# Token pooling, windowed attention, two expert layers and a gated scan layer

A Trainium2 kernel in raw Bass, and a series of changes to it. Each change is traced through the code, then its result is given.

The kernel pools windows of eight frames into 1024 tokens of width 256, then runs an attention layer with eight gated experts, a gated scan-and-attention layer, and a second attention layer with eight Gelu experts. Five hand-written streams (sync, tensor, scalar, vector, gpsimd) run in parallel and meet only through semaphores. Expert weights stream into two slots of `big`; the DMAs raise `gu_loaded` or `up_loaded`, and TensorE hands slots back through `expert_used` or `up_used`. On TensorE, ScalarE and VectorE the expert loops are `Fori` loops of `E // 2` = 4 iterations whose wait thresholds are computed from `it`. Where VectorE or ScalarE reads its own earlier result, `link` usually puts an increment on the producer and waits for it on `dve_step` or `act_step`.

## The inputs

The reference program's inputs, by name, type and shape:

~~~text
x: float32 [64, 125, 256]
L0_tok_q: float32 [4, 256]
L0_tok_Wk: float32 [256, 256]
L0_tok_Wv: float32 [256, 256]
L0_attn_W_w: float32 [768, 256]
L0_attn_W_b: float32 [768]
L0_attn_proj_w: float32 [256, 256]
L0_attn_proj_b: float32 [256]
L0_attn_ln_g: float32 [256]
L0_attn_ln_b: float32 [256]
L0_attn_rpb: float32 [1023, 16]
L0_ffn_ln_gamma: float32 [256]
L0_ffn_ln_beta: float32 [256]
L0_ffn_router_w: float32 [256, 8]
L0_ffn_gate_up_w: float32 [8, 256, 2048]
L0_ffn_down_w: float32 [8, 1024, 256]
L0_ffn_shared_gate_up_w: float32 [256, 512]
L0_ffn_shared_down_w: float32 [256, 256]
L1_attn_norm_w: float32 [256]
L1_attn_v_w: float32 [256, 256]
L1_attn_v_b: float32 [256]
L1_attn_mx_w: float32 [896, 256]
L1_attn_mx_b: float32 [896]
L1_attn_h_w: float32 [256, 256]
L1_attn_h_b: float32 [256]
L1_attn_gamma: float32 [2, 128]
L1_attn_beta: float32 [2, 128]
L1_attn_alpha_rb: float32 [1, 128]
L1_attn_beta_rb: float32 [1, 128]
L1_attn_xproj_w: float32 [48, 256]
L1_attn_dt_w: float32 [256, 16]
L1_attn_dt_b: float32 [256]
L1_attn_A_log: float32 [256, 16]
L1_attn_D_p: float32 [256]
L1_ffn_ln1_g: float32 [256]
L1_ffn_ln1_b: float32 [256]
L1_ffn_ln2_g: float32 [256]
L1_ffn_ln2_b: float32 [256]
L1_ffn_w_qkv: float32 [256, 768]
L1_ffn_w_o: float32 [256, 256]
L1_ffn_w_gate: float32 [256, 8]
L1_ffn_w1: float32 [8, 256, 1024]
L1_ffn_b1: float32 [8, 1024]
L1_ffn_w2: float32 [8, 1024, 256]
L1_ffn_b2: float32 [8, 256]
~~~

## The kernel

This version passes the check below. Parts that the changes do not touch are left out, as marked.

~~~python
from contextlib import ExitStack
import numpy as np
import concourse.bass as bass
from concourse import mybir
F32 = mybir.dt.float32
U32 = mybir.dt.uint32
ALU = mybir.AluOpType
ACT = mybir.ActivationFunctionType
AX = mybir.AxisListType
P = 128
D = 256
KD = D // P
CLIPS, FRAMES, WIN = 64, 125, 8
S = 16
TOK = CLIPS * S
T = TOK // P
HALF = TOK // 2
HT = T // 2
POOL_HEADS = 4
H, HD = 16, 16
G = 4
E = 8
F = 1024
FB = F // P
FS = 256
Z = 128
NS = 16
DTR = 16
EPS = 1e-5
NEG = -1e30
def layout(sizes):
    at, out = 0, {}
    for name, n in sizes:
        out[name] = (at, at + n)
        at += n
    return out, at
TOK_PACK, TOK_N = layout([("wk", KD * D), ("q", KD * POOL_HEADS), ("wv", KD * D), ("ident", P)])
# ... lines 38 to 41 left out
GA_PACK, GA_N = layout([
# ... lines 43 to 48 left out
ROW_PACK, ROW_N = layout([
    ("one", P), ("wv", D), ("wo", D), ("v", D), ("u", D), ("hx", D), ("h", D)])
def tower(nc, x, tok_w, l0_w, ga_w, l1_w, rows_w, moe0_gu, moe0_dn, moe1_up, moe1_dn, out, stop=99):
    ctx = ExitStack()
    with ctx:
        def sb(name, cols, rows=P, dt=F32):
            return ctx.enter_context(nc.sbuf_tensor(name, [rows, cols], dt))
        def sem(name):
            return ctx.enter_context(nc.semaphore(name))
        big = sb("big", T * WIN * D)
        tok_c = sb("tok_c", TOK_N)
        l0_c = sb("l0_c", L0_N)
        ga_c = sb("ga_c", GA_N)
        row_c = sb("row_c", ROW_N, rows=32)
        h_ = sb("h_rows", T * D)
# ... lines 64 to 74 left out
        smx = sb("smx", 2 * H)
        ssum = sb("ssum", 2 * H)
        tsc = sb("tsc", 2 * WIN * POOL_HEADS)
        tmx = sb("tmx", 2 * POOL_HEADS)
        tsum = sb("tsum", 2 * POOL_HEADS)
        wbar = sb("wbar", 2 * WIN)
        qk = sb("qk", KD * POOL_HEADS)
        lg = sb("lg", T * E)
        top = sb("top", T * 8)
        idx = sb("idx", T * 8, dt=U32)
        idf = sb("idf", T * 2)
        wgt = sb("wgt", T * 3)
        comb = sb("comb", T * E)
        comb2 = sb("comb2", T * E)
        avec = sb("avec", KD * NS)
        eb_now = sb("eb_now", 2 * FB)
        rot = sb("rot", 4 * S)
        def rows3(a):
            return a[:, 0:T * D].rearrange("p (t d) -> p t d", t=T)
        h, xh, ya, v, ub = rows3(h_), rows3(xh_), rows3(ya_), rows3(v_), rows3(ub_)
        xc = xc_[:, :].rearrange("p (k n) -> p k n", k=KD)
        frames = big[:, :].rearrange("p (t w d) -> p t w d", t=T, w=WIN)
        tail = 12288
        assert tail == 2 * (KD * 2 * F + FB * D)
        gu_w = big[:, 0:2 * KD * 2 * F].rearrange("p (b k f) -> p b k f", b=2, k=KD)
        up_w = big[:, 0:2 * KD * F].rearrange("p (b k f) -> p b k f", b=2, k=KD)
        dn_w = big[:, 2 * KD * 2 * F:tail].rearrange("p (b f d) -> p b f d", b=2, f=FB)
        gclip = big[:, tail:tail + 1024].rearrange("p (b n) -> p b n", b=2)
        gact = big[:, tail + 1024:tail + 2048].rearrange("p (b n) -> p b n", b=2)
        hid = big[:, tail + 2048:tail + 3072].rearrange("p (b n) -> p b n", b=2)
        sc = big[:, tail:tail + 1024].rearrange("p (b h c) -> p b h c", b=2, c=32)
# ... lines 106 to 132 left out
        xd = sb("xd", TOK, rows=48)
        def part(tensor, where, name, k=None, rows=P):
            a, b = where[name]
            ap = tensor[0:rows, a:b]
            return ap.rearrange("p (k n) -> p k n", k=k) if k else ap
        ident = part(tok_c, TOK_PACK, "ident")
        w0 = {n: part(l0_c, L0_PACK, n, k) for n, k in (
            ("wq", KD), ("wk", KD), ("wv", KD), ("wo", KD), ("bq", None), ("bk", None), ("mask32", None),
            ("ln_g", None), ("ln_b", None), ("gamma", None), ("beta", None), ("router", KD), ("sgu", KD),
            ("sdn", FS // P), ("iota", None))}
        rel = part(l0_c, L0_PACK, "rel").rearrange("p (h c) -> p h c", c=32)
        w1 = {n: part(l0_c, L1_PACK, n, k) for n, k in (
            ("wq", KD), ("wk", KD), ("wv", KD), ("wo", KD), ("g1", None), ("b1", None), ("g2", None),
            ("b2", None), ("router", KD), ("eb1", E))}
        eb2 = part(l0_c, L1_PACK, "eb2", rows=32)
        ga = {n: part(ga_c, GA_PACK, n, k) for n, k in (
            ("norm", None), ("v", KD), ("mx", KD), ("mxb", None), ("h", KD), ("xproj", KD), ("A", None),
            ("D", None), ("dtb", None), ("gamma", None), ("beta", None), ("cos", None), ("sin", None),
            ("al", None), ("als", None), ("be", None), ("bes", None), ("mask", None))}
        dtw = part(ga_c, GA_PACK, "dt", rows=DTR)
        row = {n: part(row_c, ROW_PACK, n, rows=32) for n in ROW_PACK}
        mask32 = sb("mask32", 32)
        iota = sb("iota", E)
        ps = ctx.enter_context(nc.psum_tensor("ps", [P, 8, 512], F32))
        w_tok, w_l0, w_ga, w_l1 = sem("w_tok"), sem("w_l0"), sem("w_ga"), sem("w_l1")
        x_in = [sem(f"x_in{t}") for t in range(T)]
        out_done = sem("out_done")
# ... lines 160 to 164 left out
        tok_out, h_ready, tok_score_taken = sem("tok_out"), sem("h_ready"), sem("tok_score_taken")
        var_ready, rstd_ready, normed, turned, cols_ready = (sem(n) for n in ("var_ready", "rstd_ready", "normed", "turned", "cols_ready"))
        qv_filled, qv_taken, k_filled, k_taken = (sem(n) for n in ("qv_filled", "qv_taken", "k_filled", "k_taken"))
        scored, shifted, exped, probs_ready = (sem(n) for n in ("scored", "shifted", "exped", "probs_ready"))
        score_taken = sem("score_taken")
        mixed, mix_copied, mix_turned, mixT_copied, projected, resid_ready = (
            sem(n) for n in ("mixed", "mix_copied", "mix_turned", "mixT_copied", "projected", "resid_ready"))
        routed, top_diff, top_exp, comb_ready = (sem(n) for n in ("routed", "top_diff", "top_exp", "comb_ready"))
        sh_filled, sh_clipped, sh_act, sh_hid, sh_down, sh_added = (
            sem(n) for n in ("sh_filled", "sh_clipped", "sh_act", "sh_hid", "sh_down", "sh_added"))
        gu_loaded = [sem(f"gu_loaded{b}") for b in range(2)]
        expert_used = sem("expert_used")
        gu_filled, clipped, silued, hid_ready, down_filled, combined = (
            sem(n) for n in ("gu_filled", "clipped", "silued", "hid_ready", "down_filled", "combined"))
        up_loaded = [sem(f"up_loaded{b}") for b in range(2)]
        up_used, eb_copied = sem("up_used"), sem("eb_copied")
        up_filled, gelued, down1_filled, combined1 = (sem(n) for n in ("up_filled", "gelued", "down1_filled", "combined1"))
        comb_turned, comb_copied, bias_filled, bias_added = (
            sem(n) for n in ("comb_turned", "comb_copied", "bias_filled", "bias_added"))
        gv_filled, gv_done, xd_filled, xd_copied = (sem(n) for n in ("gv_filled", "gv_done", "xd_filled", "xd_copied"))
        dt_filled, dt_abs, dt_log, dt_relu, dtu_ready, a_exp, a_ready = (
            sem(n) for n in ("dt_filled", "dt_abs", "dt_log", "dt_relu", "dtu_ready", "a_exp", "a_ready"))
        b_spread, c_spread, decay, b_used, c_used, scanned, y_summed = (
            sem(n) for n in ("b_spread", "c_spread", "decay", "b_used", "c_used", "scanned", "y_summed"))
        y_ready, mx_ready, zr_filled, zr_done, qk_cols, u_filled, u_done = (
            sem(n) for n in ("y_ready", "mx_ready", "zr_filled", "zr_done", "qk_cols", "u_filled", "u_done"))
        rot_ready, rot_filled, gbias_ready = sem("rot_ready"), sem("rot_filled"), sem("gbias_ready")
        g_scored, g_shifted, g_exped, g_probs, g_turned, g_copied = (
            sem(n) for n in ("g_scored", "g_shifted", "g_exped", "g_probs", "g_turned", "g_copied"))
        g_mixed, g_gated, g_out, g_silu, g_done = (sem(n) for n in ("g_mixed", "g_gated", "g_out", "g_silu", "g_done"))
        block = ctx.enter_context(nc.Block())
        NORM_SCALE = {1: (w0["gamma"], w0["beta"]), 2: (ga["norm"], None), 3: (w1["g1"], w1["b1"]), 4: (w1["g2"], w1["b2"])}
        @block.sync
        def _(sp):
            sp.dma_start(tok_c[:, :], tok_w).then_inc(w_tok, 16)
            for t in range(T):
                sp.dma_start(frames[:, t], x[t].rearrange("p (w d) -> p w d", w=WIN)).then_inc(x_in[t], 16)
            if stop >= 1:
                sp.dma_start(l0_c[:, :], l0_w).then_inc(w_l0, 16)
                sp.dma_start(row_c[:, :], rows_w).then_inc(w_l0, 16)
                sp.dma_start(ga_c[:, :], ga_w).then_inc(w_ga, 16)
            if stop >= 2:
                sp.wait_ge(tok_pooled, T)
                for b in range(2):
                    sp.dma_start(gu_w[:, b], moe0_gu[b]).then_inc(gu_loaded[b], 16)
                    sp.dma_start(dn_w[:, b], moe0_dn[b]).then_inc(gu_loaded[b], 16)
                with sp.Fori(1, E // 2) as i:
                    for b in range(2):
                        sp.wait_ge(expert_used, i * 2 + (b - 1))
                        sp.dma_start(gu_w[:, b], moe0_gu[bass.ds(i * 2 + b, 1)].rearrange("o p k f -> p (o k) f")).then_inc(gu_loaded[b], 16)
                        sp.dma_start(dn_w[:, b], moe0_dn[bass.ds(i * 2 + b, 1)].rearrange("o p f d -> p (o f) d")).then_inc(gu_loaded[b], 16)
            if stop >= 4:
                sp.wait_ge(sh_added, T)
                sp.dma_start(l0_c[:, 0:L1_N], l1_w).then_inc(w_l1, 16)
            if stop >= 5:
                for b in range(2):
                    sp.wait_ge(expert_used, E - 1 + b)
                    sp.wait_ge(expert_used, E)
                    sp.dma_start(up_w[:, b], moe1_up[b]).then_inc(up_loaded[b], 16)
                    sp.dma_start(dn_w[:, b], moe1_dn[b]).then_inc(up_loaded[b], 16)
                with sp.Fori(1, E // 2) as i:
                    for b in range(2):
                        sp.wait_ge(up_used, i * 2 + (b - 1))
                        sp.dma_start(up_w[:, b], moe1_up[bass.ds(i * 2 + b, 1)].rearrange("o p k f -> p (o k) f")).then_inc(up_loaded[b], 16)
                        sp.dma_start(dn_w[:, b], moe1_dn[bass.ds(i * 2 + b, 1)].rearrange("o p f d -> p (o f) d")).then_inc(up_loaded[b], 16)
            done = {0: (h_ready, T), 1: (h_ready, 2 * T), 2: (combined, E * T), 3: (g_done, T), 4: (h_ready, 3 * T), 5: (combined1, E * T)}[min(stop, 5)]
            sp.wait_ge(*done)
            sp.dma_start(out.rearrange("(t p) d -> p t d", p=P), h).then_inc(out_done, 16)
            sp.wait_ge(out_done, 16)
        @block.tensor
        def _(pe):
            def mm(o, a, b, start, stop_, **kw):
                return nc.tensor.matmul(o, a, b, start=start, stop=stop_, **kw)
            def turn_cols(n):
                src = xh if n == 0 else ya
                for half in range(2):
                    pe.wait_ge(normed, n * T + HT * (half + 1))
                    for k in range(KD):
                        for i in range(HT):
                            last = nc.tensor.transpose(ps[:, 2 * half + k, P * i:P * i + P],
                                                       src[:, HT * half + i, P * k:P * k + P], ident)
                        last.then_inc(turned, 1)
            def project(n, w, bias):
                jd, ja = n * 16, n * 8
                for half in range(2):
# ... lines 250 to 264 left out
                    for t in range(HT * half, HT * half + HT):
# ... lines 266 to 272 left out
                        jd += 1
            def attend(n, w, bias):
                pe.wait_ge(qv_taken, 16 * (n + 1))
                pe.wait_ge(k_taken, 8 * (n + 1))
                b0 = n * T
                def scores(t):
                    if t >= 1:
                        pe.wait_ge(score_taken, b0 + t)
                    for m in range(G):
                        for g in range(G):
                            for j in range(G):
                                tok = slice(P * t + 32 * g, P * t + 32 * g + 32)
                                c = 32 * m
                                last = mm(ps[32 * g:32 * g + 32, j, c:c + 32], qc[32 * j:32 * j + 32, m, tok],
                                          kc[32 * j:32 * j + 32, m, tok], True, True)
                    last.then_inc(scored, 1)
                def mix(t):
                    pe.wait_ge(probs_ready, b0 + t + 1)
                    if t >= 2:
                        pe.wait_ge(mix_copied, b0 + t - 1)
                    for hh in range(H):
                        for g in range(G):
                            c = HD * hh
                            q = slice(32 * g, 32 * g + 32)
                            last = mm(ps[q, 4 + t % 2, c:c + HD], pT[q, t % 2, (hh % G) * G + hh // G, :],
                                      v[q, t, HD * hh:HD * hh + HD], True, True)
                    last.then_inc(mixed, 1)
                def turn_mix(t):
                    pe.wait_ge(mix_copied, b0 + t + 1)
                    if t >= 1:
                        pe.wait_ge(mixT_copied, b0 + t)
                    for k in range(KD):
                        last = nc.tensor.transpose(ps[:, 6, P * k:P * k + P], ya[:, t, P * k:P * k + P], ident)
                    last.then_inc(mix_turned, 1)
                def out_proj(t):
                    pe.wait_ge(mixT_copied, b0 + t + 1)
                    if t >= 1:
                        pe.wait_ge(resid_ready, b0 + t)
                    o = ps[:, 7, 0:D]
                    for k in range(KD):
                        last = mm(o, oT[:, t % 2, k, :], w["wo"][:, k, :], k == 0, k == 1 and not bias)
                    if bias:
                        last = mm(o, row["one"], row["wo"], False, True)
                    last.then_inc(projected, 1)
# ... lines 317 to 325 left out
            def route(n, w):
                pe.wait_ge(cols_ready, (1, 4)[n] * 4 + 4)
                for t in range(T):
                    for k in range(KD):
                        last = mm(ps[:, 4, E * t:E * t + E], xc[:, k, P * t:P * t + P], w["router"][:, k, :], k == 0, k == 1)
                last.then_inc(routed, 1)
# ... lines 332 to 386 left out
            for half in range(2):
# ... lines 388 to 399 left out
                for fb in range(FS // P):
                    pe.wait_ge(sh_hid, 2 * half + fb + 1)
                    if half == 0 and fb == 0:
                        pe.wait_ge(comb_ready, 1)
# ... lines 404 to 409 left out
            with pe.Fori(0, E // 2) as it:
                NB = 2 * 2 * FB
                def hidden(s):
# ... lines 413 to 416 left out
                    if s >= 2:
                        pe.wait_ge(hid_ready, it * NB + pe_free)
                    tok = slice(HALF * half, HALF * half + HALF)
                    for part_, bank in ((0, s % 2), (1, 2 + s % 2)):
# ... lines 421 to 424 left out
                def down(s):
                    b, half, fb = s // (2 * FB), s // FB % 2, s % FB
                    pe.wait_ge(hid_ready, it * NB + (s + 1))
                    if fb == 0:
                        unit = s // FB
# ... lines 430 to 435 left out
                    if fb == FB - 1:
                        last.then_inc(down_filled, 1)
                        if half == 1:
                            pe.wait_ge(down_filled, it * 4 + (s // FB + 1))
                            pe.sem_inc(expert_used, 1)
                for s in range(NB):
# ... lines 442 to 448 left out
            turn_cols(2)
            pe.wait_ge(w_ga, 16)
            pe.wait_ge(cols_ready, 12)
            for half in range(2):
# ... lines 453 to 460 left out
            for t in range(T):
# ... lines 462 to 464 left out
                for k in range(KD):
                    mm(o, xc[:, k, P * t:P * t + P], ga["v"][:, k, :], k == 0, False)
                mm(o, row["one"], row["v"], False, True).then_inc(gv_filled, 1)
            pe.wait_ge(gv_done, T)
            def sum_states(n):
                for dk in range(KD):
                    pe.wait_ge(c_used, KD * n + dk + 1)
                    for half in range(2):
                        last = mm(ps[:, 2 * dk + half, :], ident, hC[:, dk, HALF * half:HALF * half + HALF],
                                  n == 0, n == NS - 1, skip_group_check=True)
                    last.then_inc(y_summed, 1)
# ... lines 476 to 501 left out
            for t in range(T):
# ... lines 503 to 505 left out
                for k in range(KD):
                    mm(o, mxT[:, k, P * t:P * t + P], ga["mx"][:, k, 0:D], k == 0, False)
                mm(o, row["one"], row["u"], False, True).then_inc(u_filled, 1)
            pe.wait_ge(qk_cols, 2)
            pe.wait_ge(zr_done, 6)
# ... lines 511 to 564 left out
            with pe.Fori(0, E // 2) as it:
                NB = 2 * 2 * FB
                def hidden1(s):
                    b, half, fb = s // (2 * FB), s // FB % 2, s % FB
                    if s % (2 * FB) == 0:
                        pe.wait_ge(up_loaded[b], it * 32 + 32)
                    if s >= 2:
                        pe.wait_ge(gelued, it * NB + (s - 1))
                    tok = slice(HALF * half, HALF * half + HALF)
                    for k in range(KD):
                        last = mm(ps[:, s % 2, :], up_w[:, b, k, P * fb:P * fb + P], xc[:, k, tok], k == 0, k == 1)
                    last.then_inc(up_filled, 1)
                def down1(s):
                    b, half, fb = s // (2 * FB), s // FB % 2, s % FB
                    pe.wait_ge(gelued, it * NB + (s + 1))
                    if fb == 0:
                        unit = s // FB
# ... lines 582 to 587 left out
                    if fb == FB - 1:
                        last.then_inc(down1_filled, 1)
                        if half == 1:
                            pe.wait_ge(down1_filled, it * 4 + (s // FB + 1))
                            pe.sem_inc(up_used, 1)
                for s in range(NB):
# ... lines 594 to 599 left out
        def _(act):
            steps = [0]
            def link(ins):
                steps[0] += 1
                ins.then_inc(act_step, 1)
                act.wait_ge(act_step, steps[0])
            def take_cols(n):
                for half in range(2):
                    for k in range(KD):
                        act.wait_ge(turned, n * 4 + 2 * half + k + 1)
                        o = xc[:, k, HALF * half:HALF * half + HALF]
                        if n == 0:
                            a = nc.scalar.copy(o, ps[:, 2 * half + k, :])
                        else:
                            g, b = NORM_SCALE[n]
                            a = nc.scalar.activation(o, ps[:, 2 * half + k, :], ACT.Identity, scale=g[:, k:k + 1],
                                                     bias=0.0 if b is None else b[:, k:k + 1])
                        a.then_inc(cols_ready, 1)
            def attend(n, w, bias):
                b0 = n * T
                for j in range(2 * G):
                    half, m = j // G, j % G
                    act.wait_ge(k_filled, n * 8 + j + 1)
                    nc.scalar.activation(kc[:, m, HALF * half:HALF * half + HALF], ps[:, 6 + j % 2, :], ACT.Identity,
                                         bias=w["bk"][:, m:m + 1] if bias else 0.0).then_inc(k_taken, 1)
                for i in range(T + 2):
                    if i < T:
                        act.wait_ge(shifted, b0 + i + 1)
                        nc.scalar.activation(sc[:, i % 2], sc[:, i % 2], ACT.Exp).then_inc(exped, 1)
                    if 1 <= i <= T:
                        t = i - 1
                        act.wait_ge(mixed, b0 + t + 1)
                        nc.scalar.copy(ya[:, t, :], ps[:, 4 + t % 2, 0:D]).then_inc(mix_copied, 1)
                    if i >= 2:
                        t = i - 2
                        act.wait_ge(mix_turned, b0 + t + 1)
                        if t >= 2:
                            act.wait_ge(projected, b0 + t - 1)
                        nc.scalar.copy(oT[:, t % 2].rearrange("p k n -> p (k n)"), ps[:, 6, 0:D]).then_inc(mixT_copied, 1)
            def route(n):
                act.wait_ge(top_diff, n + 1)
                nc.scalar.activation(wgt[:, 0:T], wgt[:, 2 * T:3 * T], ACT.Exp).then_inc(top_exp, 1)
            for t in range(T + 1):
                if t < T:
                    for b in range(4):
                        act.wait_ge(xw_turned, 4 * t + b + 1)
                        if t >= 2 and b == 0:
                            act.wait_ge(tok_scored, t - 1)
                        nc.scalar.copy(xwT[:, t % 2, 4 * b:4 * b + 4].rearrange("p w n -> p (w n)"), ps[:, b, :]).then_inc(xw_copied, 1)
                if t >= 1:
                    i = t - 1
                    act.wait_ge(pool_turned, i + 1)
                    if i >= 2:
                        act.wait_ge(tok_out, i - 1)
                    nc.scalar.copy(plT[:, i % 2].rearrange("p k n -> p (k n)"), ps[:, 5, 0:D]).then_inc(pool_copied, 1)
                if t < T:
                    act.wait_ge(tok_shift, t + 1)
# ... lines 657 to 665 left out
            route(0)
            for n in range(4):
                act.wait_ge(sh_clipped, n + 1)
                nc.scalar.activation(gact[:, n % 2], gclip[:, n % 2], ACT.Silu).then_inc(sh_act, 1)
            act.wait_ge(sh_hid, 4)
            with act.Fori(0, E // 2) as it:
                NB = 4 * FB
                for s in range(NB):
                    act.wait_ge(clipped, it * NB + (s + 1))
                    if s >= 2:
                        act.wait_ge(hid_ready, it * NB + (s - 1))
                    nc.scalar.activation(gact[:, s % 2], gclip[:, s % 2], ACT.Silu).then_inc(silued, 1)
                act.wait_ge(hid_ready, it * NB + NB)
            if stop < 3:
                return
            act.wait_ge(w_ga, 16)
            take_cols(2)
            for half in range(2):
                act.wait_ge(xd_filled, half + 1)
                nc.scalar.copy(xd[:, HALF * half:HALF * half + HALF], ps[0:48, 6 + half, :]).then_inc(xd_copied, 1)
            for j in range(4):
                act.wait_ge(dt_filled, j + 1)
                last = nc.scalar.activation(fm[:, HALF * j:HALF * j + HALF], ps[:, j, :], ACT.Abs, bias=ga["dtb"][:, j // 2:j // 2 + 1])
                last.then_inc(dt_abs, 1)
            act.wait_ge(dt_abs, 4)
            link(nc.scalar.activation(fm[:, 0:2 * TOK], fm[:, 0:2 * TOK], ACT.Exp, scale=-1.0))
            nc.scalar.activation(fm[:, 2 * TOK:4 * TOK], fm[:, 0:2 * TOK], ACT.Ln, bias=1.0).then_inc(dt_log, 1)
            nc.scalar.activation(avec[:, :], ga["A"], ACT.Exp).then_inc(a_exp, 1)
            for t in range(T):
                act.wait_ge(gv_filled, t + 1)
                nc.scalar.activation(v[:, t, :], ps[:, 4 + t % 2, 0:D], ACT.Silu).then_inc(gv_done, 1)
# ... lines 697 to 707 left out
            for j in range(6):
                m, half = j // 2, j % 2
                act.wait_ge(zr_filled, j + 1)
                tok = slice(HALF * half, HALF * half + HALF)
                o = zT[:, tok] if m == 0 else rT[:, m - 1, tok]
                nc.scalar.activation(o, ps[:, 6 + j % 2, :], ACT.Silu, bias=ga["mxb"][:, m:m + 1]).then_inc(zr_done, 1)
            for t in range(T):
                act.wait_ge(u_filled, t + 1)
                nc.scalar.activation(ub[:, t, :], ps[:, 4 + t % 2, 0:D], ACT.Sigmoid).then_inc(u_done, 1)
            for i in range(T + 3):
                if i < T:
                    act.wait_ge(g_shifted, i + 1)
                    nc.scalar.activation(gsc[:, i % 2], gsc[:, i % 2], ACT.Exp, bias=smx[:, i % 2:i % 2 + 1],
                                         accum_out=ssum[:, i % 2:i % 2 + 1]).then_inc(g_exped, 1)
                if 1 <= i <= T:
                    t = i - 1
                    act.wait_ge(g_turned, t + 1)
                    if t >= 2:
                        act.wait_ge(g_mixed, t - 1)
                    nc.scalar.copy(gpT[:, t % 2], ps[:, 2 + t % 2, 0:P]).then_inc(g_copied, 1)
                if i >= 3:
                    t = i - 3
                    act.wait_ge(g_out, t + 1)
                    if t >= 2:
                        act.wait_ge(g_done, t - 1)
                    nc.scalar.activation(ghh[:, t % 2], ps[:, 6 + t % 2, 0:D], ACT.Silu).then_inc(g_silu, 1)
            if stop < 4:
                return
            act.wait_ge(w_l1, 16)
            take_cols(3)
            attend(1, w1, False)
            if stop < 5:
                return
            take_cols(4)
            route(1)
            with act.Fori(0, E // 2) as it:
                NB = 4 * FB
                nc.scalar.copy(eb_now[:, :], w1["eb1"].rearrange("p e f -> p (e f)")[:, bass.ds(it * (2 * FB), 2 * FB)]).then_inc(eb_copied, 1)
                act.wait_ge(eb_copied, it + 1)
                for s in range(NB):
                    b, half, fb = s // (2 * FB), s // FB % 2, s % FB
                    act.wait_ge(up_filled, it * NB + (s + 1))
                    nc.scalar.activation(hid[:, s % 2], ps[:, s % 2, :], ACT.Gelu_apprx_tanh,
                                         bias=eb_now[:, b * FB + fb:b * FB + fb + 1]).then_inc(gelued, 1)
                act.wait_ge(gelued, it * NB + NB)
        @block.gpsimd
        def _(pool):
            nc.gpsimd.memset(neghalf[:, :], -0.5).then_inc(consts, 1)
            pool.wait_ge(consts, 1)
            for n in range(6 if stop >= 5 else (0, 2, 3, 4, 5)[stop]):
                pool.wait_ge(var_ready, n + 1)
                nc.gpsimd.tensor_tensor(rs[:, :], ve[:, :], neghalf[:, :], ALU.pow).then_inc(rstd_ready, 1)
        @block.vector
        def _(dve):
            steps = [0]
            def link(ins):
                steps[0] += 1
                ins.then_inc(dve_step, 1)
                dve.wait_ge(dve_step, steps[0])
            mv3 = mv[:, :].rearrange("p (t c) -> p t c", c=2)
# ... lines 768 to 770 left out
            def rstd(src):
                for t in range(T):
                    last = nc.vector.bn_stats(stat3[:, t, :], src[:, t, :])
                link(last)
                for t in range(T):
                    last = nc.vector.bn_aggr(mv3[:, t, :], stat3[:, t, :])
                link(last)
                nc.vector.tensor_scalar(ve3[:, 0, :], mv3[:, :, 1], EPS, None, ALU.add)
                norms[0] += 1
                nc.vector.tensor_scalar(ve3[:, 1, :], mv3[:, :, 1], 1.0 + EPS, EPS * EPS, ALU.mult, ALU.add).then_inc(var_ready, 1)
                dve.wait_ge(rstd_ready, norms[0])
            def norm_to(o, src, which, signal=None):
                for t in range(T):
                    last = nc.vector.tensor_scalar(o[:, t, :], src[:, t, :], mv3[:, t, 0:1], rs[:, T * which + t:T * which + t + 1],
                                                   ALU.subtract, ALU.mult)
                    if signal:
                        last.then_inc(signal, 1)
                if not signal:
                    link(last)
            def attend(n, w, bias):
                b0 = n * T
                jd = n * 16
                scale = 1.0 / 16 if bias else HD ** -0.5
                for half in range(2):
                    for m in range(G):
                        dve.wait_ge(qv_filled, jd + 1)
                        nc.vector.tensor_scalar(qc[:, m, HALF * half:HALF * half + HALF], ps[:, 4 + jd % 2, :],
                                                w["bq"][:, m:m + 1] if bias else 0.0, scale, ALU.add, ALU.mult).then_inc(qv_taken, 1)
                        jd += 1
                    for t in range(HT * half, HT * half + HT):
# ... lines 801 to 805 left out
                for i in range(T + 3):
                    if i < T:
                        t = i
                        dve.wait_ge(scored, b0 + t + 1)
                        add = (rel.rearrange("p (j m) c -> p j m c", j=G) if bias
                               else mask32[:, :].unsqueeze(1).unsqueeze(1).to_broadcast([P, G, G, 32]))
                        nc.vector.tensor_tensor(sc[:, t % 2].rearrange("p (j m) c -> p j m c", j=G),
                                                ps[:, 0:G, 0:P].rearrange("p j (m c) -> p j m c", m=G), add, ALU.add).then_inc(score_taken, 1)
# ... lines 814 to 826 left out
                            dve.wait_ge(mixed, b0 + t - 1)
                        nc.vector.transpose(pT[:, t % 2].rearrange("p h c -> p (h c)"), sc[:, t % 2].rearrange("p h c -> p (h c)")).then_inc(probs_ready, 1)
                    if i >= 3:
                        t = i - 3
                        dve.wait_ge(projected, b0 + t + 1)
                        nc.vector.tensor_tensor(ub[:, t, :], ps[:, 7, 0:D], xh[:, t, :], ALU.add).then_inc(resid_ready, 1)
                dve.wait_ge(resid_ready, b0 + T)
            def route(n):
                dve.wait_ge(routed, n + 1)
                link(nc.vector.tensor_copy(lg[:, :], ps[:, 4, 0:T * E]))
                for t in range(T):
                    last = nc.vector.max(top[:, 8 * t:8 * t + 8], lg[:, E * t:E * t + E])
                link(last)
                for t in range(T):
                    last = nc.vector.max_index(idx[:, 8 * t:8 * t + 8], top[:, 8 * t:8 * t + 8], lg[:, E * t:E * t + E])
                link(last)
                top3 = top[:, :].rearrange("p (t c) -> p t c", c=8)
                idx3 = idx[:, :].rearrange("p (t c) -> p t c", c=8)
                id3 = idf[:, :].rearrange("p (c t) -> p c t", c=2)
                w3 = wgt[:, :].rearrange("p (c t) -> p c t", c=3)
                nc.vector.tensor_tensor(w3[:, 2, :], top3[:, :, 1], top3[:, :, 0], ALU.subtract).then_inc(top_diff, 1)
                nc.vector.tensor_copy(id3[:, 0, :], idx3[:, :, 0])
                link(nc.vector.tensor_copy(id3[:, 1, :], idx3[:, :, 1]))
                dve.wait_ge(top_exp, n + 1)
                link(nc.vector.tensor_scalar(w3[:, 1, :], w3[:, 0, :], 1.0, None, ALU.add))
                link(nc.vector.reciprocal(w3[:, 1, :], w3[:, 1, :]))
                link(nc.vector.tensor_tensor(w3[:, 2, :], w3[:, 0, :], w3[:, 1, :], ALU.mult))
                c3 = comb[:, :].rearrange("p (t e) -> p t e", e=E)
                d3 = comb2[:, :].rearrange("p (t e) -> p t e", e=E)
                io = iota[:, :].unsqueeze(1).to_broadcast([P, T, E])
                nc.vector.tensor_tensor(c3, io, id3[:, 0, :].unsqueeze(2).to_broadcast([P, T, E]), ALU.is_equal)
                link(nc.vector.tensor_tensor(d3, io, id3[:, 1, :].unsqueeze(2).to_broadcast([P, T, E]), ALU.is_equal))
                nc.vector.tensor_tensor(c3, c3, w3[:, 1, :].unsqueeze(2).to_broadcast([P, T, E]), ALU.mult)
                link(nc.vector.tensor_tensor(d3, d3, w3[:, 2, :].unsqueeze(2).to_broadcast([P, T, E]), ALU.mult))
                nc.vector.tensor_tensor(c3, c3, d3, ALU.add).then_inc(comb_ready, 1)
                dve.wait_ge(comb_ready, n + 1)
            dve.wait_ge(qk_sum, 1)
            nc.vector.tensor_copy(qk[:, :], ps[:, 7, 0:KD * POOL_HEADS]).then_inc(qk_ready, 1)
            for i in range(T + 1):
                if i >= 1:
# ... lines 867 to 874 left out
                    link(nc.vector.tensor_reduce(wb, a, AX.X, ALU.add))
                    link(nc.vector.tensor_scalar(wb, wb, 1.0 / POOL_HEADS, None, ALU.mult))
                    dve.wait_ge(x_in[t], 16)
                    if t >= 2:
                        dve.wait_ge(pool_turned, t - 1)
                    o = pooled[:, t % 2, :]
                    link(nc.vector.tensor_scalar(o, frames[:, t, 0, :], wb[:, 0:1], None, ALU.mult))
                    for w in range(1, WIN):
                        last = nc.vector.scalar_tensor_tensor(o, frames[:, t, w, :], wb[:, w:w + 1], o, ALU.mult, ALU.add)
# ... lines 884 to 923 left out
            def gate_times_up(n, filled, clip_, acted, ready):
                def clip():
                    nc.vector.tensor_scalar(gclip[:, n % 2], ps[:, n % 2, :], -10.0, 10.0, ALU.max, ALU.min).then_inc(clip_, 1)
                def mult():
                    nc.vector.tensor_tensor(hid[:, n % 2], gact[:, n % 2], ps[:, 2 + n % 2, :], ALU.mult).then_inc(ready, 1)
                return clip, mult
# ... lines 930 to 941 left out
            with dve.Fori(0, E // 2) as it:
                NB = 4 * FB
                def combine(unit):
                    b, half = unit // 2, unit % 2
                    dve.wait_ge(down_filled, it * 4 + (unit + 1))
                    for i in range(HT):
                        t = HT * half + i
                        if unit >= 2:
                            dve.wait_ge(combined, it * 4 * HT + HT * (unit - 1))
                        nc.vector.scalar_tensor_tensor(h[:, t, :], ps[:, 4 + t // 2, D * (t % 2):D * (t % 2) + D],
                                                       comb[:, bass.ds(it * 2 + (E * t + b), 1)], h[:, t, :],
                                                       ALU.mult, ALU.add).then_inc(combined, 1)
                for s in range(NB + 1):
                    if s < NB:
                        clip, mult = gate_times_up(s, gu_filled, clipped, silued, hid_ready)
                        dve.wait_ge(gu_filled, it * NB + (s + 1))
                        if s >= 2:
                            dve.wait_ge(silued, it * NB + (s - 1))
                        clip()
                    if s >= 1:
                        p = s - 1
                        _, mult = gate_times_up(p, gu_filled, clipped, silued, hid_ready)
                        dve.wait_ge(silued, it * NB + (p + 1))
                        mult()
                    if s >= FB and s % FB == 2:
                        combine(s // FB - 1)
                combine(3)
                dve.wait_ge(combined, it * 4 * HT + 4 * HT)
            if stop < 3:
                return
            rstd(h)
            norm_to(xh, h, 0)
            norm_to(ya, h, 1, normed)
            dve.wait_ge(w_ga, 16)
            for j, (a, b) in enumerate((("al", "als"), ("be", "bes"))):
                link(nc.vector.tensor_scalar(rot[:, 0:S], ga["cos"], ga[a], None, ALU.mult))
                link(nc.vector.scalar_tensor_tensor(rot[:, S:2 * S], ga["sin"], ga[b], rot[:, 0:S], ALU.mult, ALU.add))
                o = (rot_a, rot_b)[j].rearrange("p (b s) -> p b s", s=S)
                nc.vector.tensor_copy(o, rot[:, S:2 * S].unsqueeze(1).to_broadcast([P, P // S, S])).then_inc(rot_ready, 1)
# ... lines 981 to 992 left out
            dve.wait_ge(a_exp, 1)
            nc.vector.tensor_scalar(avec[:, :], avec[:, :], -1.0, None, ALU.mult).then_inc(a_ready, 1)
            for n in range(NS):
                dve.wait_ge(b_spread, n + 1)
# ... lines 997 to 1019 left out
            for i in range(T + 4):
# ... lines 1021 to 1025 left out
                if 1 <= i <= T:
# ... lines 1027 to 1029 left out
                    link(nc.vector.reciprocal(sm, sm))
                    nc.vector.tensor_scalar(gsc[:, t % 2], gsc[:, t % 2], sm, None, ALU.mult).then_inc(g_probs, 1)
                if 2 <= i <= T + 1:
                    t = i - 2
# ... lines 1034 to 1078 left out
STOP = 99
def kernel(**inp):
# ... lines 1081 to 1084 left out
    def blocks(w):
        k, n = w.shape
        return w.reshape(k // P, P, n).transpose(1, 0, 2).reshape(P, -1)
    def per_feature(b):
        return b.reshape(-1, P).T
    def everywhere(b):
        return np.broadcast_to(b, (P, b.shape[-1]))
    def padded_heads(w):
        w = w.reshape(w.shape[0], H, HD)
        out = np.zeros((w.shape[0], H, 32), f32)
        out[:, :, :HD] = w
        return out.reshape(w.shape[0], H * 32)
    def on_rows(w, rows=P):
        out = np.zeros((rows, w.shape[1]), f32)
        out[:w.shape[0]] = w
        return out
    def pack(parts, where, n, rows=P):
        out = np.zeros((rows, n), f32)
        for name, (s, e) in where.items():
            out[:, s:e] = parts[name]
        return out
# ... lines 1106 to 1156 left out
    def expert_blocks(w3):
        e, k, n = w3.shape
        return np.ascontiguousarray(w3.reshape(e, k // P, P, n).transpose(0, 2, 1, 3))
# ... lines 1160 to 1164 left out
    args = [nc.dram_tensor(n, v_.shape, F32, kind="ExternalInput").ap() for n, v_ in arrays.items()]
    out = nc.dram_tensor("out", (TOK, D), F32, kind="ExternalOutput").ap()
# ... lines 1167 to 1170 left out
~~~

## The check

Each version is built for the chip and then run in the instruction-level simulator with its race detector on. The run must end, and the outputs must be finite and agree with the reference within bounds. A version can fail by a data race (a PSUM bank conflict among them), a semaphore race, a deadlock, NaN or inf, wrong values, a read of memory that it has not written, or a refusal by the build. The simulator fills memory that was never written with NaN and refuses most reads of bytes that still belong to an earlier tile.

## Change 1, to the kernel above

~~~diff
--- before.py
+++ after.py
@@ -839,7 +839,6 @@
                 link(last)
                 for t in range(T):
                     last = nc.vector.max_index(idx[:, 8 * t:8 * t + 8], top[:, 8 * t:8 * t + 8], lg[:, E * t:E * t + E])
-                link(last)
                 top3 = top[:, :].rearrange("p (t c) -> p t c", c=8)
                 idx3 = idx[:, :].rearrange("p (t c) -> p t c", c=8)
                 id3 = idf[:, :].rearrange("p (c t) -> p c t", c=2)
~~~

The change removes the `link(last)` that followed the `max_index` loop in `route`, leaving the `top_diff` subtraction between that loop and the copies into `id3`. Two things are to be checked: whether every `max_index` write to `idx` is complete before the `tensor_copy` instructions read `idx3`, and whether the later `link` waits on `dve_step` still match the increments issued.

`T` is 8, so the loop issues eight `max_index` instructions, each writing eight columns of `idx`, and none of them now carries an increment. The subtraction behind them signals `top_diff`, on which ScalarE waits and VectorE does not. `nc.vector.tensor_copy(id3[:, 0, :], idx3[:, :, 0])` then reads columns 0, 8, up to 56, one from each write. VectorE's last wait in front of it is the `link(last)` that closes the `max` loop, ahead of the first `max_index`. Not even the oldest `idx` write is ordered before this read by a semaphore.

The Trainium skill (VectorE: DVE Perf Modes) says the pipeline flush does not make a same-engine read-after-write safe, yet one intervening instruction removed the stale reads it measured. The subtraction is such an instruction, so what breaks here is the race detector's rule.

`link` raises `steps[0]` and attaches one increment in the same call, so the remaining `dve_step` waits still match. The copy's unordered read of `idx` is a data race.

Verdict: it fails with a data race.

Result: the version failed with a data race.

~~~text
RaceCondition: Single-core race (core 0)
READ(idx) without proper synchronization with prior op WRITE(idx) which is DVE instruction #306, but this READ is only synchronized with DVE instructions through #305.
Prior Instruction I-5662 : DVE MaxIndex wait:S[dve_step]>=151 out=[dt.uint32@idx_set:[[64, 128], [1, 8]]] in=[dt.float32@top_set:[[64, 128], [1, 8]], dt.float32@lg_set:[[64, 128], [1, 8]]] 
Current Instruction I-5671 : DVE TensorCopy out=[dt.float32@idf_set:[[16, 128], [1, 8]]] in=[dt.uint32@idx_set:[[64, 128], [8, 8]]] 
~~~

## Change 2, to the kernel above

This one passes the check and is taken as given; a later change starts from it.

~~~diff
--- before.py
+++ after.py
@@ -839,12 +839,12 @@
                 link(last)
                 for t in range(T):
                     last = nc.vector.max_index(idx[:, 8 * t:8 * t + 8], top[:, 8 * t:8 * t + 8], lg[:, E * t:E * t + E])
-                link(last)
                 top3 = top[:, :].rearrange("p (t c) -> p t c", c=8)
                 idx3 = idx[:, :].rearrange("p (t c) -> p t c", c=8)
                 id3 = idf[:, :].rearrange("p (c t) -> p c t", c=2)
                 w3 = wgt[:, :].rearrange("p (c t) -> p c t", c=3)
                 nc.vector.tensor_tensor(w3[:, 2, :], top3[:, :, 1], top3[:, :, 0], ALU.subtract).then_inc(top_diff, 1)
+                link(last if False else nc.vector.tensor_copy(iota[:, 0:1], iota[:, 0:1]))
                 nc.vector.tensor_copy(id3[:, 0, :], idx3[:, :, 0])
                 link(nc.vector.tensor_copy(id3[:, 1, :], idx3[:, :, 1]))
                 dve.wait_ge(top_exp, n + 1)
@@ -962,6 +962,8 @@
                         p = s - 1
                         _, mult = gate_times_up(p, gu_filled, clipped, silued, hid_ready)
                         dve.wait_ge(silued, it * NB + (p + 1))
+                        if p >= 2:
+                            dve.wait_ge(hid_used(p), 0) if False else None
                         mult()
                     if s >= FB and s % FB == 2:
                         combine(s // FB - 1)
~~~

## Change 3, on top of change 2

This one passes the check and is taken as given; a later change starts from it.

~~~diff
--- before.py
+++ after.py
@@ -962,8 +962,6 @@
                         p = s - 1
                         _, mult = gate_times_up(p, gu_filled, clipped, silued, hid_ready)
                         dve.wait_ge(silued, it * NB + (p + 1))
-                        if p >= 2:
-                            dve.wait_ge(hid_used(p), 0) if False else None
                         mult()
                     if s >= FB and s % FB == 2:
                         combine(s // FB - 1)
~~~

## Change 4, to the kernel above

~~~diff
--- before.py
+++ after.py
@@ -202,7 +202,6 @@
             if stop >= 1:
                 sp.dma_start(l0_c[:, :], l0_w).then_inc(w_l0, 16)
                 sp.dma_start(row_c[:, :], rows_w).then_inc(w_l0, 16)
-                sp.dma_start(ga_c[:, :], ga_w).then_inc(w_ga, 16)
             if stop >= 2:
                 sp.wait_ge(tok_pooled, T)
                 for b in range(2):
@@ -213,6 +212,8 @@
                         sp.wait_ge(expert_used, i * 2 + (b - 1))
                         sp.dma_start(gu_w[:, b], moe0_gu[bass.ds(i * 2 + b, 1)].rearrange("o p k f -> p (o k) f")).then_inc(gu_loaded[b], 16)
                         sp.dma_start(dn_w[:, b], moe0_dn[bass.ds(i * 2 + b, 1)].rearrange("o p f d -> p (o f) d")).then_inc(gu_loaded[b], 16)
+            if stop >= 3:
+                sp.dma_start(ga_c[:, :], ga_w).then_inc(w_ga, 16)
             if stop >= 4:
                 sp.wait_ge(sh_added, T)
                 sp.dma_start(l0_c[:, 0:L1_N], l1_w).then_inc(w_l1, 16)
~~~

The change moves the DMA into `ga_c` from the early loads to after the first expert-weight loop on the sync queue, and issues it only when `stop >= 3`. Two things are to be checked: whether no engine waits on `w_ga` ahead of work that the queue's `tok_pooled` and `expert_used` waits depend on, and whether every read of `ga_c` is ordered after `w_ga` reaches 16.

The moved DMA sits behind `sp.wait_ge(tok_pooled, T)` and the weight loop, whose highest wait is `expert_used` at 3 * 2 + 0 = 6. TensorE raises `expert_used` twice per iteration inside its own loop, 8 times in all, so three iterations suffice. TensorE's `pe.wait_ge(w_ga, 16)` comes after that loop and `turn_cols(2)`. ScalarE's stands after `if stop < 3:`, past its loop. VectorE's follows `norm_to(ya, h, 1, normed)`, which also feeds the `normed` counts 20 and 24 that `turn_cols(2)` needs. GpSimd waits only on `consts` and `var_ready`. The sync queue can therefore drain its loop while the others work, and no circle closes.

`w_ga` receives one increment of 16, from this DMA alone, and each wait asks for the full 16. ScalarE waits directly before `take_cols(2)` reads `ga["norm"]`; VectorE waits before `ga["cos"]`; TensorE waits before the `ga["v"]` matmuls. `STOP` is 99, so the `stop >= 3` guard holds. The pack is in place before those reads.

Verdict: it passes the check.

Result: the version passed the check.

## Change 5, on top of change 3

~~~diff
--- before.py
+++ after.py
@@ -839,6 +839,7 @@
                 link(last)
                 for t in range(T):
                     last = nc.vector.max_index(idx[:, 8 * t:8 * t + 8], top[:, 8 * t:8 * t + 8], lg[:, E * t:E * t + E])
+                link(last)
                 top3 = top[:, :].rearrange("p (t c) -> p t c", c=8)
                 idx3 = idx[:, :].rearrange("p (t c) -> p t c", c=8)
                 id3 = idf[:, :].rearrange("p (c t) -> p c t", c=2)
~~~

The change adds `link(last)` after the `max_index` loop in `route`, keeping the later `link` on the self-copy of `iota[:, 0:1]`. Two things are to be checked: whether the added wait on `dve_step` covers all `max_index` writes to `idx` before `id3` is filled, and whether the `iota` self-copy leaves `iota` unchanged and complete before the `is_equal` instructions read it.

After the loop `last` names the eighth `max_index`, which writes `idx` columns 56 to 63. The added `link(last)` puts one `dve_step` increment on it and makes VectorE wait for it before the subtraction. The other seven, writing columns 0 to 55, stand ahead of it in the same queue, which the Trainium skill (PSUM — Partial Sum Buffer) calls strict FIFO for VectorE. The copies into `id3` read columns `8t` and `8t + 1` after that wait and after the self-copy's. Each `link` call adds one to `steps[0]` and one increment, so three successive links take three successive values and none waits for a count that is never reached.

`iota` is fp32 with eight columns. The self-copy reads column 0 and writes column 0 in the same dtype, one element per partition, so no element is replaced before it is read. Its own `link` waits for it, and the `is_equal` instructions come later, after the `id3` link and `dve.wait_ge(top_exp, n + 1)`. They read a finished and unchanged `iota`.

Verdict: it passes the check.

Result: the version passed the check.
